# A change to a kernel

A Trainium2 kernel in raw Bass. Each change is traced through the code before it is run; then its result is given, and at the end why.

## The inputs

The reference program's inputs, by name, type and shape:

~~~text
x: float32 [8192, 64]
adj: float32 [8192, 8192]
L0_gnn_weight: float32 [64, 64]
L1_gnn_W1: float32 [64, 64]
L1_gnn_wih1: float32 [192, 64]
L1_gnn_whh1: float32 [192, 64]
L1_gnn_bih1: float32 [192]
L1_gnn_bhh1: float32 [192]
L1_gnn_W2: float32 [64, 64]
L1_gnn_wih2: float32 [192, 64]
L1_gnn_whh2: float32 [192, 64]
L1_gnn_bih2: float32 [192]
L1_gnn_bhh2: float32 [192]
~~~

## The kernel

This version passes the check below.

~~~python
from collections import Counter
from contextlib import ExitStack
import numpy as np
import concourse.bass as bass
from concourse import mybir
from concourse.alu_op_type import AluOpType as ALU
N, C = 8192, 64
P = 128
B = 512
NB = N // B
KT = B // P
EPS = 1e-5
G = 3 * C
SLOTS = 13
BANKS = 4
HOLDS = 5
SUMS = 3
WEIGHTS_LOAD, WEIGHTS_ROW = 60, 4
FIRST = ((15, 16), (12, 15), (8, 12), (0, 8))
US = {"double": 3.46, "single": 1.74, "block": 2.49, "landing": 2.2, "project": 0.6, "turn": 0.65, "gates": 1.55,
      "back": 0.45, "flush": 0.75, "norm": 3.6, "root": 0.5, "h": 0.8, "turned": 1.5, "reset": 0.5, "argument": 0.95,
      "update": 0.95, "keep": 0.95, "tanh": 0.5, "state": 0.95, "y3": 0.5, "halves": 1.0, "hop": 0.2, "begin": 9.0, "inputs": 8.0}
NEVER = 1e9
PRODUCTS = {"A1": (1,), "D1": (1, 2), "B": (2,), "D3": (3, 2), "A3": (3,)}
class Plan:
    def __init__(self):
        self.order = {"pe": [], "dve": [], "act": []}
        self.uses, self.loads, self.groups, self.gates = [], [], [], []
        self.free = {"pe": US["begin"], "dve": 0.0, "act": 0.0}
        self.bank_free = [0.0] * BANKS
        self.slot_free = [0.0] * SLOTS
        self.slot_loads = [0] * SLOTS
        self.slot_last = [None] * SLOTS
        self.dma = US["inputs"]
        self.gates_free = 0.0
        self.issued = 0
        self.known = {2: {}, 3: {}}
        self.held = {}
        self.left = Counter({(p, r): NB for p in (1, 2, 3) for r in range(NB)})
        self.coming, self.steps, self.number = [], [], 0
        self.run()
    def later(self, at, engine, stage, arg, us, then=None):
        self.number += 1
        self.coming.append((at, self.number, engine, stage, arg, us, then))
        self.coming.sort(key=lambda x: x[:2])
    def advance(self, upto):
        while self.coming and self.coming[0][0] <= upto:
            at, _, engine, stage, arg, us, then = self.coming.pop(0)
            end = max(at, self.free[engine]) + us
            self.free[engine] = end
            self.order[engine].append((stage, arg))
            if then:
                then(end + US["hop"])
    def step(self, at, stage, arg):
        self.number += 1
        self.steps.append((at, self.number, stage, arg))
    def ended(self, product, row, at):
        if product == 1:
            self.step(at, "project", row)
        else:
            self.step(at, "gates", self.gates.index((product, row)))
    def opened(self, e, at):
        self.known[3][self.gates[e][1]] = at
        self.gates_free = at
    def do_step(self, at, stage, arg):
        self.order["pe"].append((stage, arg))
        self.free["pe"] = at + US[stage]
        after = self.free["pe"] + US["hop"]
        if stage == "project":
            def h(at):
                self.later(at, "dve", "h", arg, US["h"], lambda at: self.known[2].update({arg: at}))
            self.later(after, "dve", "norm", arg, US["norm"], lambda at: self.later(at, "act", "root", arg, US["root"], h))
        elif stage == "turn":
            self.later(after, "act", "turned", arg, US["turned"])
        elif stage == "back":
            self.later(after, "act", "y3", arg, US["y3"], lambda at: self.opened(arg, at))
        else:
            self.issued += 1
            product, row = self.gates[arg]
            def state(at):
                if product == 2:
                    self.step(at, "back", arg)
                    self.later(at, "act", "halves", arg, US["halves"])
            def update(at):
                done.append(at)
                self.gates_free = max(done) if product == 3 and len(done) == 2 else NEVER
                self.later(at, "dve", "keep", arg, US["keep"])
            def tanh(at):
                done.append(at)
                self.gates_free = max(done) if product == 3 and len(done) == 2 else NEVER
                self.later(at, "act", "tanh", arg, US["tanh"],
                           lambda at: self.later(at, "dve", "state", arg, US["state"] + 0.45 * (product == 3), state))
            done = []
            self.gates_free = NEVER
            self.later(after - 0.3, "act", "update", arg, US["update"], update)
            self.later(after - 0.5, "act", "reset", arg, US["reset"],
                       lambda at: self.later(at, "dve", "argument", arg, US["argument"], tanh))
    def close(self):
        if not self.groups or self.groups[-1]["closed"]:
            return
        g, group = len(self.groups) - 1, self.groups[-1]
        group["closed"] = True
        def flushed(at):
            self.bank_free[g % BANKS] = at
            for product, row in group["ends"]:
                self.ended(product, row, at)
        us = US["flush"] * (1 if group["kind"] == "D" and not group["ends"] else 2)
        self.later(self.free["pe"] + US["hop"], "dve", "flush", g, us, flushed)
    def ready(self, kind, row, k):
        second = self.known[2].get(k, NEVER) if kind in ("D1", "D3", "B") else 0.0
        third = self.known[3].get(k, NEVER) if kind in ("D3", "A3") else 0.0
        if any(p > 1 and self.left[p, row] == 1 for p in PRODUCTS[kind]) and self.issued <= len(self.gates) - SUMS:
            return NEVER
        return max(second, third)
    def use(self, kind, row, k, hold):
        if not self.groups or self.groups[-1]["closed"] or (self.groups[-1]["kind"], self.groups[-1]["row"]) != (kind[0], row):
            self.close()
            self.advance(self.free["pe"])
            bank = len(self.groups) % BANKS
            while self.bank_free[bank] == NEVER:
                self.advance(self.coming[0][0])
            begin, self.bank_free[bank] = max(self.free["pe"], self.bank_free[bank]), NEVER
            self.groups.append({"kind": kind[0], "row": row, "products": PRODUCTS[kind], "closed": False, "ends": []})
        else:
            begin = self.free["pe"]
        group = self.groups[-1]
        if (row, k) in self.held:
            load = self.held.pop((row, k))
            first = False
            slot = self.loads[load]["slot"]
        else:
            slot = min(range(SLOTS), key=lambda s: (self.slot_free[s], s))
            self.dma = max(self.dma, self.slot_free[slot] + US["landing"]) + US["block"]
            begin = max(begin, self.dma + US["hop"])
            load = len(self.loads)
            first = True
            self.loads.append({"block": (row, k), "slot": slot, "turn": self.slot_loads[slot], "after": self.slot_last[slot]})
            self.slot_loads[slot] += 1
        for product in PRODUCTS[kind]:
            self.left[product, row] -= 1
            if not self.left[product, row]:
                group["ends"].append((product, row))
                if product > 1:
                    self.gates.append((product, row))
                    if product == 2:
                        self.do_step(max(self.free["pe"], begin - US["turn"]), "turn", len(self.gates) - 1)
        self.order["pe"].append(("use", len(self.uses)))
        self.uses.append({"kind": kind, "row": row, "k": k, "load": load, "first": first,
                          "group": len(self.groups) - 1, "opens": "last" not in group})
        group["last"] = len(self.uses) - 1
        self.slot_last[slot] = len(self.uses)
        self.free["pe"] = max(begin, self.free["pe"]) + US["double" if kind[0] == "D" else "single"]
        self.slot_free[slot] = NEVER if hold else self.free["pe"]
        if hold:
            self.held[row, k] = load
        if group["ends"]:
            self.close()
    def run(self):
        todo = []
        for r in range(NB):
            column = [("D1", i, r - 1) for i in range(r + 1, NB) if r]
            todo += column * (r == 1) + [("A1", r, k) for k in range(NB - 1, r - 1, -1)] + [("D1", r, r - 1)] * (r > 0)
            todo += [("B", r, r)] + column * (r > 1)
        for r in range(NB - 1, -1, -1):
            todo += [("D3", r, k) for k in range(NB - 1, r, -1)]
            todo += [("A3", i, r + 1 + (r < 2)) for i in range(r + 1 + (r < 2), NB) if r != 1]
        todo += [("A3", i, k) for i in range(NB) for k in (1, 0) if k <= i]
        def due():
            found = [x for x in self.steps if x[0] <= self.free["pe"] and (x[2] != "gates" or self.gates_free <= self.free["pe"])]
            return min(found) if found else None
        while todo or self.coming or self.steps:
            now = self.free["pe"]
            self.advance(now)
            if step := due():
                self.steps.remove(step)
                self.do_step(now, *step[2:])
                continue
            if use := next((x for x in todo if self.ready(*x) <= now), None):
                todo.remove(use)
                self.use(*use, hold=use[0] == "A1" and use[1] == use[2])
                continue
            early = next((x for x in todo if x[0] == "D3" and self.ready("B", *x[1:]) <= now), None)
            if early:
                _, row, k = early
                todo.remove(early)
                todo.insert(next(n for n, x in enumerate(todo) if x[0] == "A3" and x[2] == k), ("A3", row, k))
                self.use("B", row, k, hold=len(self.held) < HOLDS)
                continue
            self.close()
            waits = [x[0] for x in self.steps] + [at for of in self.known.values() for at in of.values()]
            waits += [self.gates_free] + [x[0] for x in self.coming[:1]]
            self.free["pe"] = min((x for x in waits if now < x < NEVER), default=now)
def build(nc, blocks, x, consts_in_, staged_in, out):
    f32 = mybir.dt.float32
    ACT = mybir.ActivationFunctionType
    AX = mybir.AxisListType
    plan = Plan()
    USES, LOADS, GROUPS, GATES = plan.uses, plan.loads, plan.groups, plan.gates
    FIRST_LAYER = {e: sum(p == 2 for p, _ in GATES[:e]) for e, (product, _) in enumerate(GATES) if product == 2}
    HALVES = {GATES[e][1]: i + 1 for i, e in enumerate(arg for stage, arg in plan.order["act"] if stage == "halves")}
    STEPS_TO, steps = {}, 0
    for stage, e in plan.order["dve"]:
        if stage in ("argument", "keep", "state"):
            steps += 1
            STEPS_TO[stage, e] = steps
            steps += stage == "state" and GATES[e][0] == 3
    ctx = ExitStack()
    with ctx:
        def sb(name, shape, dt=f32):
            return ctx.enter_context(nc.sbuf_tensor(name, shape, dt))
        def pb(name, shape):
            return ctx.enter_context(nc.psum_tensor(name, shape, f32))
        def sem(name):
            return ctx.enter_context(nc.semaphore(name))
        raw = sb("raw", [P, SLOTS, KT, B])
        part = sb("part", [P, NB, B])
        x1w = sb("x1w", [P, NB * KT * C + C])
        x1 = x1w[:, :NB * KT * C].rearrange("p (b k c) -> p b k c", b=NB, k=KT)
        y13 = sb("y13", [P, NB, KT, C])
        y2 = sb("y2", [P, NB, KT, C])
        consts = sb("consts", [P, P + 2 * G])
        w0 = [x1w[:C, NB * KT * C:], x1w[C:, NB * KT * C:]]
        ident = consts[:, :P]
        wc = [consts[:, P + i * G:P + (i + 1) * G] for i in range(2)]
        bias = sb("bias", [P, 2, 5])
        agg = sb("agg", [P, B // 2])
        mt_all = sb("mt", [P, SUMS, B])
        mt = [mt_all[:, i, :] for i in range(SUMS)]
        dev = sb("dev", [P, KT, C])
        sq = sb("sq", [P, KT, C])
        st = sb("st", [P, 5, KT])
        r = sb("r", [P, B // 2])
        z = [sb(f"z{i}", [P, B // 2]) for i in range(2)]
        z_off = [sb(f"z_off{i}", [P, B // 2]) for i in range(2)]
        zh = [sb(f"zh{i}", [P, B // 2]) for i in range(2)]
        n = [sb(f"n{i}", [P, B // 2]) for i in range(2)]
        h_new = sb("h_new", [P, B // 2])
        acc = pb("acc", [P, BANKS, B])
        ps = pb("ps", [P, 4, B])
        ps_r, ps_z = ps[:, 0, :B // 2], ps[:, 0, B // 2:]
        ps_nh, ps_y3 = ps[:, 1, :B // 2], ps[:, 1, B // 2:]
        ps_ni = ps[:, 2, :B // 2]
        ps_h, ps_x1 = ps[:, 3, :B // 2], ps[:, 3, B // 2:]
        ps_x = ps[:, 2:, :P]
        ps_f = ps[:, 0, :]
        SIDES = (slice(0, C), slice(C, P))
        def piece(ap, s):
            return ap.rearrange("p (c s n) -> p s c n", s=2, n=P)[:, s, :, :]
        def packed(ap):
            return ap.rearrange("p (c n) -> p c n", n=P)
        def rows_of(batch, first):
            lo, hi = FIRST[batch]
            return part[:, first:first + 4, :].rearrange("p a (k c) -> p (a k) c", c=C)[:, :(hi - lo) * KT, :]
        def x_rows(batch):
            lo, hi = FIRST[batch]
            return x1[:, lo:hi, :, :].rearrange("p a k c -> p (a k) c")
        def y1_rows(batch):
            lo, hi = FIRST[batch]
            return y13[:, lo:hi, :, :].rearrange("p a k c -> p (a k) c")
        def stat(batch, i):
            lo, hi = FIRST[batch]
            at = (batch * 5 + i) * 32
            return part[:, 8:10, :].rearrange("p a b -> p (a b)")[:, at:at + (hi - lo) * KT]
        def spread(batch, i):
            lo, hi = FIRST[batch]
            return stat(batch, i).unsqueeze(2).to_broadcast([P, (hi - lo) * KT, C])
        staged = mt_all[:, :, :].rearrange("p a b -> p (a b)")[:, :8 * C + 12]
        fold_l = staged[:C, :2 * C].rearrange("p (l c) -> p l c", l=2)
        fold_r = staged[:C, 2 * C:8 * C].rearrange("p (l c) -> p l c", l=2)
        bias_raw = staged[:, 8 * C:].rearrange("p (l c) -> p l c", l=2)
        loaded = [sem(f"loaded{s}") for s in range(SLOTS)]
        used = sem("used")
        flush_half = sem("flush_half")
        flushed = sem("flushed")
        x_in = [sem(f"x_in{b}") for b in range(len(FIRST))]
        consts_in = sem("consts_in")
        zeroed = sem("zeroed")
        table_in = sem("table_in")
        bias_step = sem("bias_step")
        folded = sem("folded")
        weights_ready = sem("weights_ready")
        y1_step = sem("y1_step")
        y1_dev = sem("y1_dev")
        y1_sq = sem("y1_sq")
        y1_var = sem("y1_var")
        y1_std = sem("y1_std")
        y1_inv = sem("y1_inv")
        y1_ready = sem("y1_ready")
        e1_agg = sem("e1_agg")
        e1_out = sem("e1_out")
        e1_step = sem("e1_step")
        e1_var = sem("e1_var")
        e1_std = sem("e1_std")
        e1_inv = sem("e1_inv")
        y2_ready = sem("y2_ready")
        g_turn = sem("g_turn")
        g_turned = sem("g_turned")
        g_sum = sem("g_sum")
        g_reset = sem("g_reset")
        g_new = sem("g_new")
        g_r = sem("g_r")
        g_z = sem("g_z")
        g_step = sem("g_step")
        g_arg = sem("g_arg")
        g_n = sem("g_n")
        g_state = sem("g_state")
        g_back = sem("g_back")
        g_halves = sem("g_halves")
        y3_ready = sem("y3_ready")
        stored = sem("stored")
        block = ctx.enter_context(nc.Block())
        CONSTS = 2
        @block.sync
        def _(sp):
            for b, (lo, hi) in enumerate(FIRST):
                end = hi * KT * C if b else NB * KT * C + C
                sp.dma_start(x1w[:, lo * KT * C:end], x[:, lo * KT * C:end]).then_inc(x_in[b], 16)
            for i, load in enumerate(LOADS):
                if i == WEIGHTS_LOAD:
                    sp.dma_start(staged, staged_in).then_inc(consts_in, 16)
                    sp.dma_start(consts[:, :], consts_in_).then_inc(consts_in, 16)
                row, k = load["block"]
                slot = load["slot"]
                if load["after"] is not None:
                    sp.wait_ge(used, load["after"])
                sp.dma_start(raw[:, slot, :, :].rearrange("p k b -> p (k b)"), blocks[row, k, :, :])\
                    .then_inc(loaded[slot], 16)
            for product, row in GATES:
                if product == 3:
                    sp.wait_ge(g_state, GATES.index((product, row)) + 1)
                    sp.dma_start(out[row, :, :], x1[:, row, :, :]).then_inc(stored, 16)
            sp.wait_ge(stored, 16 * NB)
        @block.scalar
        def _(act):
            act.wait_ge(zeroed, 1)
            nc.scalar.activation(st[:, 1, :], st[:, 0, :], ACT.Sqrt).then_inc(table_in, 1)
            def y1_square(b):
                act.wait_ge(y1_dev, b + 1)
                nc.scalar.activation(rows_of(b, 4), rows_of(b, 0), ACT.Square).then_inc(y1_sq, 1)
            def y1_root(b):
                act.wait_ge(y1_var, b + 1)
                nc.scalar.activation(stat(b, 3), stat(b, 2), ACT.Sqrt).then_inc(y1_std, 1)
            for b in range(len(FIRST)):
                y1_square(b)
                y1_root(b)
            def root(row):
                act.wait_ge(e1_var, row + 1)
                nc.scalar.activation(st[:, 3, :], st[:, 2, :], ACT.Sqrt).then_inc(e1_std, 1)
            def turned(e):
                product, row = GATES[e]
                act.wait_ge(g_turn, FIRST_LAYER[e] + 1)
                if e >= SUMS:
                    act.wait_ge(g_state, e - SUMS + 1)
                for s, side in enumerate(SIDES):
                    nc.scalar.copy(piece(mt[e % SUMS][:C, :], s), packed(ps_h[side, :]))
                nc.scalar.copy(x1[:, row, :, :].rearrange("p k c -> p (k c)"), ps_x1).then_inc(g_turned, 1)
            def reset(e):
                act.wait_ge(g_reset, e + 1)
                if e:
                    act.wait_ge(g_arg, e)
                nc.scalar.activation(r[:, :], ps_r, ACT.Sigmoid, bias=bias[:, GATES[e][0] - 2, 0:1]).then_inc(g_r, 1)
            def update(e):
                layer = GATES[e][0] - 2
                act.wait_ge(g_reset, e + 1)
                if e >= 2:
                    act.wait_ge(g_state, e - 1)
                nc.scalar.activation(z[e % 2][:, :], ps_z, ACT.Sigmoid, bias=bias[:, layer, 1:2])
                nc.scalar.activation(z_off[e % 2][:, :], ps_z, ACT.Sigmoid, bias=bias[:, layer, 2:3], scale=-1.0).then_inc(g_z, 1)
            def tanh(e):
                act.wait_ge(g_arg, e + 1)
                nc.scalar.activation(n[e % 2][:, :], n[e % 2][:, :], ACT.Tanh, bias=bias[:, GATES[e][0] - 2, 3:4])\
                    .then_inc(g_n, 1)
            def y3(e):
                act.wait_ge(g_back, FIRST_LAYER[e] + 1)
                nc.scalar.activation(y13[:, GATES[e][1], :, :].rearrange("p k c -> p (k c)"), ps_y3, ACT.Relu)\
                    .then_inc(y3_ready, 1)
            def halves_of_state(e):
                act.wait_ge(g_state, e + 1)
                for s, side in enumerate(SIDES):
                    last = nc.scalar.activation(piece(part[C:, GATES[e][1], :], s), packed(h_new[side, :]), ACT.Relu)
                last.then_inc(g_halves, 1)
            for stage, arg in plan.order["act"]:
                if stage == "root":
                    root(arg)
                elif stage == "turned":
                    turned(arg)
                elif stage == "reset":
                    reset(arg)
                elif stage == "update":
                    update(arg)
                elif stage == "tanh":
                    tanh(arg)
                elif stage == "y3":
                    y3(arg)
                elif stage == "halves":
                    halves_of_state(arg)
        @block.vector
        def _(dve):
            nc.vector.memset(st[:, 0, :], 1.0).then_inc(zeroed, 1)
            Y1_STEPS = 3
            def y1_first(b):
                dve.wait_ge(x_in[b], 16)
                nc.vector.tensor_reduce(stat(b, 0), x_rows(b), AX.X, ALU.add).then_inc(y1_step, 1)
                dve.wait_ge(y1_step, Y1_STEPS * b + 1)
                nc.vector.tensor_scalar(stat(b, 1), stat(b, 0), -1.0 / C, None, ALU.mult).then_inc(y1_step, 1)
                dve.wait_ge(y1_step, Y1_STEPS * b + 2)
                if b:
                    dve.wait_ge(y1_ready, b)
                nc.vector.tensor_tensor(rows_of(b, 0), x_rows(b), spread(b, 1), ALU.add).then_inc(y1_dev, 1)
                dve.wait_ge(y1_sq, b + 1)
                nc.vector.tensor_reduce(stat(b, 0), rows_of(b, 4), AX.X, ALU.add).then_inc(y1_step, 1)
                dve.wait_ge(y1_step, Y1_STEPS * b + 3)
                nc.vector.tensor_scalar(stat(b, 2), stat(b, 0), 1.0 / C, EPS, ALU.mult, ALU.add).then_inc(y1_var, 1)
            def y1_second(b):
                dve.wait_ge(y1_std, b + 1)
                nc.vector.reciprocal(stat(b, 4), stat(b, 3)).then_inc(y1_inv, 1)
                dve.wait_ge(y1_inv, b + 1)
                nc.vector.scalar_tensor_tensor(out=y1_rows(b), in0=rows_of(b, 0), scalar=0.0, in1=spread(b, 4),
                                               op0=ALU.max, op1=ALU.mult).then_inc(y1_ready, 1)
            def weights():
                dve.wait_ge(consts_in, 16 * CONSTS)
                nc.vector.tensor_tensor(bias[:, :, 0:2], bias_raw[:, :, 0:2], bias_raw[:, :, 3:5], ALU.add).then_inc(bias_step, 1)
                nc.vector.tensor_copy(bias[:, :, 3:5], bias_raw[:, :, 2:6:3])
                dve.wait_ge(bias_step, 1)
                nc.vector.tensor_scalar(bias[:, :, 2:3], bias[:, :, 1:2], -1.0, None, ALU.mult)
                dve.wait_ge(folded, 1)
                nc.vector.tensor_copy(wc[0][C:, :], ps_f[C:, :G])
                nc.vector.tensor_copy(wc[1][:C, :], ps_f[:C, :G]).then_inc(weights_ready, 1)
            last_flush = {}
            touched = set()
            halves = Counter()
            def flush(g):
                group = GROUPS[g]
                row, bank = group["row"], acc[:, g % BANKS, :]
                dve.wait_ge(used, group["last"] + 1)
                if row in last_flush:
                    dve.wait_ge(flushed, last_flush[row])
                def target(product, side):
                    if (product, row) not in group["ends"]:
                        return part[side, row, :]
                    if product == 3:
                        return part[side, row, :]
                    e = GATES.index((product, row))
                    if e >= SUMS:
                        dve.wait_ge(g_state, e - SUMS + 1)
                    return mt[e % SUMS][side, :]
                def add(product, side):
                    if product == 1 and (1, row) in group["ends"]:
                        for s, to in enumerate(SIDES):
                            if (product, row) in touched:
                                last = nc.vector.tensor_tensor(packed(agg[to, :]), piece(bank[side, :], s),
                                                               piece(part[side, row, :], s), ALU.add)
                            else:
                                last = nc.vector.tensor_copy(packed(agg[to, :]), piece(bank[side, :], s))
                        return last
                    if (product, row) in touched:
                        return nc.vector.tensor_tensor(target(product, side), bank[side, :], part[side, row, :], ALU.add)
                    return nc.vector.tensor_copy(target(product, side), bank[side, :])
                def add_other(product, side, other):
                    if product == 1 and (1, row) in group["ends"]:
                        for s, to in enumerate(SIDES):
                            last = nc.vector.tensor_tensor(packed(agg[to, :]), piece(bank[other, :], s), packed(agg[to, :]), ALU.add)
                        return last
                    dst = target(product, side)
                    return nc.vector.tensor_tensor(dst, bank[other, :], dst, ALU.add)
                sides = {1: slice(0, C), 2: slice(C, P), 3: slice(0, C)}
                products = group["products"]
                fresh = [p for p in products if (p, row) not in touched]
                if len(products) == 2 and not group["ends"] and len(fresh) in (0, 2):
                    if fresh:
                        last = nc.vector.tensor_copy(part[:, row, :], bank)
                    else:
                        last = nc.vector.tensor_tensor(part[:, row, :], bank, part[:, row, :], ALU.add)
                elif len(products) == 2:
                    for p in products:
                        last = add(p, sides[p])
                else:
                    product, = products
                    side, other = (slice(0, C), slice(C, P))[::1 if product != 2 else -1]
                    halves[0] += 1
                    add(product, side).then_inc(flush_half, 1)
                    dve.wait_ge(flush_half, halves[0])
                    last = add_other(product, side, other)
                last.then_inc(flushed, 1)
                for p in products:
                    touched.add((p, row))
                for product, _ in group["ends"]:
                    dve.wait_ge(flushed, g + 1)
                    dve.sem_inc(e1_agg if product == 1 else g_sum, 1)
                last_flush[row] = g + 1
            E1_STEPS = 6
            def norm(row):
                def step(i, ins):
                    ins.then_inc(e1_step, 1)
                    dve.wait_ge(e1_step, row * E1_STEPS + i)
                if row == 0:
                    dve.wait_ge(table_in, 1)
                dve.wait_ge(e1_out, row + 1)
                x_row = x1[:, row, :, :].rearrange("p (c s) f -> p s c f", s=2)
                step(1, nc.vector.tensor_tensor(x_row, x_row, ps_x.rearrange("p s (c f) -> p s c f", f=C), ALU.add))
                step(2, nc.vector.tensor_reduce(st[:, 0, :], x1[:, row, :, :], AX.X, ALU.add))
                step(3, nc.vector.tensor_scalar(st[:, 1, :], st[:, 0, :], -1.0 / C, None, ALU.mult))
                step(4, nc.vector.tensor_tensor(dev[:, :, :], x1[:, row, :, :],
                                                st[:, 1, :].unsqueeze(2).to_broadcast([P, KT, C]), ALU.add))
                step(5, nc.vector.tensor_tensor(sq[:, :, :], dev[:, :, :], dev[:, :, :], ALU.mult))
                step(6, nc.vector.tensor_reduce(st[:, 0, :], sq[:, :, :], AX.X, ALU.add))
                nc.vector.tensor_scalar(st[:, 2, :], st[:, 0, :], 1.0 / C, EPS, ALU.mult, ALU.add).then_inc(e1_var, 1)
            def h(row):
                dve.wait_ge(e1_std, row + 1)
                nc.vector.reciprocal(st[:, 4, :], st[:, 3, :]).then_inc(e1_inv, 1)
                dve.wait_ge(e1_inv, row + 1)
                nc.vector.scalar_tensor_tensor(out=y2[:, row, :, :], in0=dev[:, :, :], scalar=0.0,
                                               in1=st[:, 4, :].unsqueeze(2).to_broadcast([P, KT, C]),
                                               op0=ALU.max, op1=ALU.mult).then_inc(y2_ready, 1)
            def argument(e):
                bias_nh = bias[:, GATES[e][0] - 2, 4:5]
                dve.wait_ge(g_r, e + 1)
                dve.wait_ge(g_new, e + 1)
                if e >= 2:
                    dve.wait_ge(g_state, e - 1)
                nc.vector.scalar_tensor_tensor(out=n[e % 2][:, :], in0=ps_nh, scalar=bias_nh, in1=r[:, :],
                                               op0=ALU.add, op1=ALU.mult).then_inc(g_step, 1)
                dve.wait_ge(g_step, STEPS_TO["argument", e])
                nc.vector.tensor_tensor(n[e % 2][:, :], n[e % 2][:, :], ps_ni, ALU.add).then_inc(g_arg, 1)
            def keep(e):
                product, row = GATES[e]
                dve.wait_ge(g_z, e + 1)
                if product == 2:
                    old = mt[e % SUMS][:C, :]
                    dve.wait_ge(g_turned, FIRST_LAYER[e] + 1)
                else:
                    old = part[C:, row, :]
                    dve.wait_ge(g_halves, HALVES[row])
                if e >= 2:
                    dve.wait_ge(g_state, e - 1)
                for s, side in enumerate(SIDES):
                    last = nc.vector.tensor_tensor(packed(zh[e % 2][side, :]), packed(z[e % 2][side, :]), piece(old, s), ALU.mult)
                last.then_inc(g_step, 1)
            def state(e):
                product, row = GATES[e]
                dve.wait_ge(g_n, e + 1)
                nc.vector.tensor_tensor(n[e % 2][:, :], n[e % 2][:, :], z_off[e % 2][:, :], ALU.mult).then_inc(g_step, 1)
                dve.wait_ge(g_step, STEPS_TO["state", e])
                if e and GATES[e - 1][0] == 2:
                    dve.wait_ge(g_back, FIRST_LAYER[e - 1] + 1)
                    dve.wait_ge(g_halves, HALVES[GATES[e - 1][1]])
                last = nc.vector.tensor_tensor(h_new[:, :], n[e % 2][:, :], zh[e % 2][:, :], ALU.add)
                if product == 2:
                    last.then_inc(g_state, 1)
                else:
                    last.then_inc(g_step, 1)
                    dve.wait_ge(g_step, STEPS_TO["state", e] + 1)
                    x_row = x1[:, row, :, :].rearrange("p k c -> p (k c)")
                    nc.vector.scalar_tensor_tensor(out=x_row, in0=h_new[:, :], scalar=0.0, in1=x_row,
                                                   op0=ALU.max, op1=ALU.add).then_inc(g_state, 1)
            for b in range(len(FIRST)):
                y1_first(b)
                y1_second(b)
            for stage, arg in plan.order["dve"]:
                if stage == "flush":
                    flush(arg)
                elif stage == "norm":
                    norm(arg)
                elif stage == "h":
                    h(arg)
                    if arg == WEIGHTS_ROW:
                        weights()
                elif stage == "argument":
                    argument(arg)
                elif stage == "keep":
                    keep(arg)
                elif stage == "state":
                    state(arg)
        @block.tensor
        def _(pe):
            def fold():
                pe.wait_ge(consts_in, 16 * CONSTS)
                nc.tensor.matmul(ps_f[C:, :G], fold_l[:, 0, :], fold_r[:, 0, :], start=True, stop=True)
                nc.tensor.matmul(ps_f[:C, :G], fold_l[:, 1, :], fold_r[:, 1, :], start=True, stop=True)\
                    .then_inc(folded, 1)
            seen = {1: 0, 2: 0, 3: 0}
            def operand(product, k):
                if product == 1:
                    need = 1 + next(b for b, (lo, hi) in enumerate(FIRST) if lo <= k < hi)
                    ready = y1_ready
                elif product == 2:
                    need = k + 1
                    ready = y2_ready
                else:
                    need = 1 + [arg for stage, arg in plan.order["act"] if stage == "y3"].index(GATES.index((2, k)))
                    ready = y3_ready
                if need > seen[product]:
                    pe.wait_ge(ready, need)
                    seen[product] = need
            def use(n):
                u = USES[n]
                g = u["group"]
                slot = LOADS[u["load"]]["slot"]
                products = PRODUCTS[u["kind"]]
                bank = acc[:, g % BANKS, :]
                opens, closes = u["opens"], GROUPS[g]["last"] == n
                for p in products:
                    operand(p, u["k"])
                if opens and g >= BANKS:
                    pe.wait_ge(flushed, g - BANKS + 1)
                if u["first"]:
                    pe.wait_ge(loaded[slot], 16 * (LOADS[u["load"]]["turn"] + 1))
                for kt in range(KT):
                    moving = raw[:, slot, kt, :]
                    if len(products) == 2:
                        for half, side in enumerate((slice(0, C), slice(C, P))):
                            last = nc.tensor.matmul(bank[side, :], (y13, y2)[half][:, u["k"], kt, :], moving,
                                                    start=opens and kt == 0, stop=closes and kt == KT - 1)
                    else:
                        half = 1 if products == (2,) else 0
                        side = slice(0, C) if kt % 2 == 0 else slice(C, P)
                        last = nc.tensor.matmul(bank[side, :], (y13, y2)[half][:, u["k"], kt, :], moving,
                                                start=opens and kt < 2, stop=closes and kt >= KT - 2)
                last.then_inc(used, 1)
            def project(row):
                pe.wait_ge(e1_agg, row + 1)
                if row == 0:
                    pe.wait_ge(x_in[0], 16)
                for i in range(KT // 2):
                    for s, side in enumerate(SIDES):
                        last = nc.tensor.matmul(ps_x[:, s, i * C:(i + 1) * C], agg[side, i * P:(i + 1) * P], w0[s],
                                                start=True, stop=True)
                last.then_inc(e1_out, 1)
            def turn(e):
                row = GATES[e][1]
                if FIRST_LAYER[e]:
                    pe.wait_ge(g_turned, FIRST_LAYER[e])
                pe.wait_ge(y2_ready, row + 1)
                for of, to in ((y2, ps_h), (x1, ps_x1)):
                    for c in range(KT // 2):
                        two = of[:, row, 2 * c:2 * c + 2, :].rearrange("p k f -> p (k f)")
                        last = nc.tensor.transpose(to[:, c * P:(c + 1) * P], two, ident)
                last.then_inc(g_turn, 1)
            def gates(e):
                product, row = GATES[e]
                if product == 2:
                    sums, w, of_sum, of_state = mt[e % SUMS], wc[0], SIDES[1], SIDES[0]
                    pe.wait_ge(g_turned, FIRST_LAYER[e] + 1)
                else:
                    sums, w, of_sum, of_state = part[:, row, :], wc[1], SIDES[0], SIDES[1]
                    pe.wait_ge(g_halves, HALVES[row])
                pe.wait_ge(g_sum, e + 1)
                if e == 0:
                    pe.wait_ge(weights_ready, 1)
                if e:
                    pe.wait_ge(g_arg, e)
                    pe.wait_ge(g_z, e)
                    if GATES[e - 1][0] == 2:
                        pe.wait_ge(y3_ready, FIRST_LAYER[e - 1] + 1)
                for s, side in enumerate(SIDES):
                    nc.tensor.matmul(packed(ps_r[side, :]), w[:, :C], piece(sums, s), start=True, stop=True)
                for s, side in enumerate(SIDES):
                    last = nc.tensor.matmul(packed(ps_z[side, :]), w[:, C:2 * C], piece(sums, s), start=True, stop=True)
                last.then_inc(g_reset, 1)
                for s, side in enumerate(SIDES):
                    for of, to in ((of_state, ps_nh), (of_sum, ps_ni)):
                        last = nc.tensor.matmul(packed(to[side, :]), w[of, 2 * C:], piece(sums[of, :], s), start=True, stop=True)
                last.then_inc(g_new, 1)
            def back(e):
                pe.wait_ge(g_state, e + 1)
                for c in range(KT // 2):
                    last = nc.tensor.transpose(ps_y3[:, c * P:(c + 1) * P], h_new[:, c * P:(c + 1) * P], ident)
                last.then_inc(g_back, 1)
            for stage, arg in plan.order["pe"]:
                if stage == "use":
                    use(arg)
                elif stage == "project":
                    project(arg)
                    if arg == WEIGHTS_ROW:
                        fold()
                elif stage == "turn":
                    turn(arg)
                elif stage == "gates":
                    gates(arg)
                elif stage == "back":
                    back(arg)
def kernel(x, adj, L0_gnn_weight, L1_gnn_W1, L1_gnn_wih1, L1_gnn_whh1, L1_gnn_bih1, L1_gnn_bhh1,
           L1_gnn_W2, L1_gnn_wih2, L1_gnn_whh2, L1_gnn_bih2, L1_gnn_bhh2):
    import concourse.bacc as bacc
    from concourse.bass_utils import run_bass_kernel_spmd
    def lay(a):
        return np.ascontiguousarray(np.asarray(a))
    def biases(bih, bhh):
        both = np.concatenate([np.asarray(bih).reshape(3, C), np.asarray(bhh).reshape(3, C)])
        return np.tile(both.T, (2, 1))
    consts = np.zeros((P, P + 2 * G), np.float32)
    consts[:, :P] = np.eye(P, dtype=np.float32)
    consts[:C, P:P + G] = np.asarray(L1_gnn_whh1).T
    consts[C:, P + G:] = np.asarray(L1_gnn_whh2).T
    staged = np.zeros((P, 8 * C + 12), np.float32)
    staged[:C, :C] = np.asarray(L1_gnn_W1).T
    staged[:C, C:2 * C] = np.asarray(L1_gnn_W2).T
    staged[:C, 2 * C:5 * C] = np.asarray(L1_gnn_wih1).T
    staged[:C, 5 * C:8 * C] = np.asarray(L1_gnn_wih2).T
    staged[:, 8 * C:8 * C + 6] = biases(L1_gnn_bih1, L1_gnn_bhh1)
    staged[:, 8 * C + 6:] = biases(L1_gnn_bih2, L1_gnn_bhh2)
    blocks = lay(np.asarray(adj).reshape(NB, B, NB, KT, P).transpose(0, 2, 4, 3, 1)).reshape(NB, NB, P, KT * B)
    arrays = {
        "blocks": blocks,
        "x": lay(np.concatenate([np.asarray(x).reshape(NB, KT, P, C).transpose(2, 0, 1, 3).reshape(P, -1),
                                 np.tile(np.asarray(L0_gnn_weight), (2, 1))], axis=1)),
        "consts": consts,
        "staged": staged,
    }
    nc = bacc.Bacc("TRN2", target_bir_lowering=False, num_devices=1)
    args = [nc.dram_tensor(f"in_{n}", a.shape, mybir.dt.from_np(a.dtype), kind="ExternalInput").ap()
            for n, a in arrays.items()]
    out = nc.dram_tensor("out_x", (NB, P, KT * C), mybir.dt.float32, kind="ExternalOutput").ap()
    build(nc, *args, out)
    r = run_bass_kernel_spmd(nc, [{f"in_{n}": a for n, a in arrays.items()}], core_ids=[0])
    got = r.results[0]["out_x"]
    return got.reshape(NB, 2, C, KT // 2, P).transpose(0, 3, 1, 4, 2).reshape(N, C)
~~~

## The check

Each version is built for the chip and then run in the instruction-level simulator with its race detector on. The run must end, and the outputs must be finite and agree with the reference within bounds. A version can fail by a data race, a semaphore race, a deadlock, NaN or inf, wrong values, a read of memory that it has not written, or a refusal by the build. The simulator fills memory that was never written with NaN and refuses most reads of bytes that still belong to an earlier tile.

## Change 1, to the kernel above

~~~diff
--- before.py
+++ after.py
@@ -15,10 +15,11 @@
 BANKS = 4
 HOLDS = 5
 SUMS = 3
+SQUARE = 32
 WEIGHTS_LOAD, WEIGHTS_ROW = 60, 4
 FIRST = ((15, 16), (12, 15), (8, 12), (0, 8))
-US = {"double": 3.46, "single": 1.74, "block": 2.49, "landing": 2.2, "project": 0.6, "turn": 0.65, "gates": 1.55,
-      "back": 0.45, "flush": 0.75, "norm": 3.6, "root": 0.5, "h": 0.8, "turned": 1.5, "reset": 0.5, "argument": 0.95,
+US = {"double": 3.46, "single": 1.74, "block": 2.49, "landing": 2.2, "project": 0.6, "turn": 0.6, "gates": 1.55,
+      "back": 0.45, "flush": 0.75, "norm": 3.6, "root": 0.5, "h": 0.8, "turned": 2.6, "lay": 0.6, "laid": 3.8, "rest": 30.0, "reset": 0.5, "argument": 0.95,
       "update": 0.95, "keep": 0.95, "tanh": 0.5, "state": 0.95, "y3": 0.5, "halves": 1.0, "hop": 0.2, "begin": 9.0, "inputs": 8.0}
 NEVER = 1e9
 PRODUCTS = {"A1": (1,), "D1": (1, 2), "B": (2,), "D3": (3, 2), "A3": (3,)}
@@ -36,6 +37,7 @@
         self.issued = 0
         self.known = {2: {}, 3: {}}
         self.held = {}
+        self.joins = {}
         self.left = Counter({(p, r): NB for p in (1, 2, 3) for r in range(NB)})
         self.coming, self.steps, self.number = [], [], 0
         self.run()
@@ -58,7 +60,11 @@
         if product == 1:
             self.step(at, "project", row)
         else:
-            self.step(at, "gates", self.gates.index((product, row)))
+            self.joined(self.gates.index((product, row)), at, 1 + (product == 2))
+    def joined(self, e, at, parts):
+        self.joins.setdefault(e, []).append(at)
+        if len(self.joins[e]) == parts:
+            self.step(max(self.joins[e]), "gates", e)
     def opened(self, e, at):
         self.known[3][self.gates[e][1]] = at
         self.gates_free = at
@@ -67,11 +73,13 @@
         self.free["pe"] = at + US[stage]
         after = self.free["pe"] + US["hop"]
         if stage == "project":
+            def known(at):
+                self.known[2][arg] = at
+                self.later(at + US["rest"] * (arg == NB - 1), "dve", "lay", arg, US["lay"],
+                           lambda at: self.later(at, "act", "laid", arg, US["laid"]))
             def h(at):
-                self.later(at, "dve", "h", arg, US["h"], lambda at: self.known[2].update({arg: at}))
+                self.later(at, "dve", "h", arg, US["h"], known)
             self.later(after, "dve", "norm", arg, US["norm"], lambda at: self.later(at, "act", "root", arg, US["root"], h))
-        elif stage == "turn":
-            self.later(after, "act", "turned", arg, US["turned"])
         elif stage == "back":
             self.later(after, "act", "y3", arg, US["y3"], lambda at: self.opened(arg, at))
         else:
@@ -143,7 +151,9 @@
                 if product > 1:
                     self.gates.append((product, row))
                     if product == 2:
-                        self.do_step(max(self.free["pe"], begin - US["turn"]), "turn", len(self.gates) - 1)
+                        def turned(at, e=len(self.gates) - 1):
+                            self.later(at, "act", "turned", e, US["turned"], lambda at: self.joined(e, at, 2))
+                        self.later(max(self.free["pe"], begin - US["hop"]), "dve", "turn", len(self.gates) - 1, US["turn"], turned)
         self.order["pe"].append(("use", len(self.uses)))
         self.uses.append({"kind": kind, "row": row, "k": k, "load": load, "first": first,
                           "group": len(self.groups) - 1, "opens": "last" not in group})
@@ -227,6 +237,7 @@
         mt_all = sb("mt", [P, SUMS, B])
         mt = [mt_all[:, i, :] for i in range(SUMS)]
         dev = sb("dev", [P, KT, C])
+        yt = [sb(f"yt{i}", [P, KT, C]) for i in range(2)]
         sq = sb("sq", [P, KT, C])
         st = sb("st", [P, 5, KT])
         r = sb("r", [P, B // 2])
@@ -238,12 +249,13 @@
         acc = pb("acc", [P, BANKS, B])
         ps = pb("ps", [P, 4, B])
         ps_r, ps_z = ps[:, 0, :B // 2], ps[:, 0, B // 2:]
-        ps_nh, ps_y3 = ps[:, 1, :B // 2], ps[:, 1, B // 2:]
+        ps_nh = ps[:, 1, :B // 2]
         ps_ni = ps[:, 2, :B // 2]
-        ps_h, ps_x1 = ps[:, 3, :B // 2], ps[:, 3, B // 2:]
+        ps_y3 = ps[:, 3, B // 2:]
         ps_x = ps[:, 2:, :P]
         ps_f = ps[:, 0, :]
         SIDES = (slice(0, C), slice(C, P))
+        SQUARES = [slice(i, i + SQUARE) for i in range(0, P, SQUARE)]
         def piece(ap, s):
             return ap.rearrange("p (c s n) -> p s c n", s=2, n=P)[:, s, :, :]
         def packed(ap):
@@ -293,6 +305,8 @@
         e1_std = sem("e1_std")
         e1_inv = sem("e1_inv")
         y2_ready = sem("y2_ready")
+        x_lay = sem("x_lay")
+        x_laid = sem("x_laid")
         g_turn = sem("g_turn")
         g_turned = sem("g_turned")
         g_sum = sem("g_sum")
@@ -347,13 +361,24 @@
                 act.wait_ge(e1_var, row + 1)
                 nc.scalar.activation(st[:, 3, :], st[:, 2, :], ACT.Sqrt).then_inc(e1_std, 1)
             def turned(e):
-                product, row = GATES[e]
                 act.wait_ge(g_turn, FIRST_LAYER[e] + 1)
                 if e >= SUMS:
                     act.wait_ge(g_state, e - SUMS + 1)
-                for s, side in enumerate(SIDES):
-                    nc.scalar.copy(piece(mt[e % SUMS][:C, :], s), packed(ps_h[side, :]))
-                nc.scalar.copy(x1[:, row, :, :].rearrange("p k c -> p (k c)"), ps_x1).then_inc(g_turned, 1)
+                of = yt[FIRST_LAYER[e] % 2][:, :, :].rearrange("p k (h f) -> p k h f", f=SQUARE)
+                to = mt[e % SUMS][:C, :].rearrange("p (k n) -> p k n", k=KT)
+                for h in range(C // SQUARE):
+                    for at in SQUARES:
+                        last = nc.scalar.copy(to[SQUARES[h], :, at], of[at, :, h, :])
+                last.then_inc(g_turned, 1)
+            def laid(row):
+                act.wait_ge(x_lay, row + 1)
+                of = sq[:, :, :].rearrange("p (c s) (h f) -> p s h c f", s=2, f=SQUARE)
+                to = x1[:, row, :, :].rearrange("p k c -> p (k c)").rearrange("p (c n) -> p c n", n=P)
+                for s in range(2):
+                    for h in range(C // SQUARE):
+                        for at in SQUARES:
+                            last = nc.scalar.copy(to[SQUARES[2 * s + h], :, at], of[at, s, h, :, :])
+                last.then_inc(x_laid, 1)
             def reset(e):
                 act.wait_ge(g_reset, e + 1)
                 if e:
@@ -382,6 +407,8 @@
             for stage, arg in plan.order["act"]:
                 if stage == "root":
                     root(arg)
+                elif stage == "laid":
+                    laid(arg)
                 elif stage == "turned":
                     turned(arg)
                 elif stage == "reset":
@@ -502,6 +529,8 @@
                 step(3, nc.vector.tensor_scalar(st[:, 1, :], st[:, 0, :], -1.0 / C, None, ALU.mult))
                 step(4, nc.vector.tensor_tensor(dev[:, :, :], x1[:, row, :, :],
                                                 st[:, 1, :].unsqueeze(2).to_broadcast([P, KT, C]), ALU.add))
+                if row:
+                    dve.wait_ge(x_laid, row)
                 step(5, nc.vector.tensor_tensor(sq[:, :, :], dev[:, :, :], dev[:, :, :], ALU.mult))
                 step(6, nc.vector.tensor_reduce(st[:, 0, :], sq[:, :, :], AX.X, ALU.add))
                 nc.vector.tensor_scalar(st[:, 2, :], st[:, 0, :], 1.0 / C, EPS, ALU.mult, ALU.add).then_inc(e1_var, 1)
@@ -512,6 +541,16 @@
                 nc.vector.scalar_tensor_tensor(out=y2[:, row, :, :], in0=dev[:, :, :], scalar=0.0,
                                                in1=st[:, 4, :].unsqueeze(2).to_broadcast([P, KT, C]),
                                                op0=ALU.max, op1=ALU.mult).then_inc(y2_ready, 1)
+            def lay(row):
+                dve.wait_ge(y2_ready, row + 1)
+                nc.vector.transpose(sq[:, :, :].rearrange("p k c -> p (k c)"),
+                                    x1[:, row, :, :].rearrange("p k c -> p (k c)")).then_inc(x_lay, 1)
+            def turn(e):
+                dve.wait_ge(y2_ready, GATES[e][1] + 1)
+                if FIRST_LAYER[e] >= 2:
+                    dve.wait_ge(g_turned, FIRST_LAYER[e] - 1)
+                nc.vector.transpose(yt[FIRST_LAYER[e] % 2][:, :, :].rearrange("p k c -> p (k c)"),
+                                    y2[:, GATES[e][1], :, :].rearrange("p k c -> p (k c)")).then_inc(g_turn, 1)
             def argument(e):
                 bias_nh = bias[:, GATES[e][0] - 2, 4:5]
                 dve.wait_ge(g_r, e + 1)
@@ -550,6 +589,7 @@
                 else:
                     last.then_inc(g_step, 1)
                     dve.wait_ge(g_step, STEPS_TO["state", e] + 1)
+                    dve.wait_ge(x_laid, row + 1)
                     x_row = x1[:, row, :, :].rearrange("p k c -> p (k c)")
                     nc.vector.scalar_tensor_tensor(out=x_row, in0=h_new[:, :], scalar=0.0, in1=x_row,
                                                    op0=ALU.max, op1=ALU.add).then_inc(g_state, 1)
@@ -565,6 +605,10 @@
                     h(arg)
                     if arg == WEIGHTS_ROW:
                         weights()
+                elif stage == "lay":
+                    lay(arg)
+                elif stage == "turn":
+                    turn(arg)
                 elif stage == "argument":
                     argument(arg)
                 elif stage == "keep":
@@ -626,16 +670,6 @@
                         last = nc.tensor.matmul(ps_x[:, s, i * C:(i + 1) * C], agg[side, i * P:(i + 1) * P], w0[s],
                                                 start=True, stop=True)
                 last.then_inc(e1_out, 1)
-            def turn(e):
-                row = GATES[e][1]
-                if FIRST_LAYER[e]:
-                    pe.wait_ge(g_turned, FIRST_LAYER[e])
-                pe.wait_ge(y2_ready, row + 1)
-                for of, to in ((y2, ps_h), (x1, ps_x1)):
-                    for c in range(KT // 2):
-                        two = of[:, row, 2 * c:2 * c + 2, :].rearrange("p k f -> p (k f)")
-                        last = nc.tensor.transpose(to[:, c * P:(c + 1) * P], two, ident)
-                last.then_inc(g_turn, 1)
             def gates(e):
                 product, row = GATES[e]
                 if product == 2:
@@ -650,8 +684,6 @@
                 if e:
                     pe.wait_ge(g_arg, e)
                     pe.wait_ge(g_z, e)
-                    if GATES[e - 1][0] == 2:
-                        pe.wait_ge(y3_ready, FIRST_LAYER[e - 1] + 1)
                 for s, side in enumerate(SIDES):
                     nc.tensor.matmul(packed(ps_r[side, :]), w[:, :C], piece(sums, s), start=True, stop=True)
                 for s, side in enumerate(SIDES):
@@ -663,6 +695,8 @@
                 last.then_inc(g_new, 1)
             def back(e):
                 pe.wait_ge(g_state, e + 1)
+                if FIRST_LAYER[e]:
+                    pe.wait_ge(y3_ready, FIRST_LAYER[e])
                 for c in range(KT // 2):
                     last = nc.tensor.transpose(ps_y3[:, c * P:(c + 1) * P], h_new[:, c * P:(c + 1) * P], ident)
                 last.then_inc(g_back, 1)
@@ -673,8 +707,6 @@
                     project(arg)
                     if arg == WEIGHTS_ROW:
                         fold()
-                elif stage == "turn":
-                    turn(arg)
                 elif stage == "gates":
                     gates(arg)
                 elif stage == "back":
~~~

### Trace

1. The diff, in order.
   - `SQUARE = 32`. `US` reprices "turn" and "turned" and adds "lay", "laid", "rest".
   - Plan: `joins`/`joined` make a first-layer gate step wait for both its flush and its `turned`. "project" chains `lay` (DVE) then `laid` (ACT) after `h`, with row 15 delayed by 30. "turn" moves from the PE order to the DVE order.
   - Buffers: `yt` gains two [128, 4, 64] tiles. `ps_y3` moves from bank 1 to bank 3. `ps_h` and `ps_x1` go.
   - Semaphores `x_lay`, `x_laid` are added.
   - ACT: `turned` becomes eight copies from `yt`. `laid` is sixteen copies from `sq` into `x1`.
   - DVE: `norm` waits `x_laid` before step 5. `lay`, `turn` are new. The product-3 `state` waits `x_laid`.
   - PE: `turn` is removed. The `y3_ready` wait leaves `gates` and enters `back`.

2. Space. In bytes per partition: raw 106496, part 32768, x1w 16640, y13 and y2 32768, consts 2048, bias 40, agg 1024, mt 6144, dev and sq 2048, st 80, r 1024, the four z/z_off/zh/n pairs 8192, h_new 1024. That is 210296. `yt` adds 2048, giving 212344. The Trainium skill's SBUF page leaves about 208 KiB, or about 212,800. The margin is about 500 bytes, and rounding bias and st up to 32 bytes takes 40 of them. It fits narrowly. The two added semaphores fit.

3. Layout of `turned`. The VectorE page says the transpose handles independent 32×32 blocks, so yt[32i+a, k, 32h+b] = y2[32i+b, k, 32h+a]. The wanted value is mt[32h+a, 128k+32i+b] = y2[32i+b, k, 32h+a]. The copy `to[SQUARES[h], :, at] = of[at, :, h, :]` has shape [32, 4, 32] on both sides and delivers that. Four squares times two h values cover all of `mt[:C]`.

4. Layout of `laid`. With k = 2c+s, the old transpose placed feature f of k at partition 64s+f, column 128c+p. The copy writes `SQUARES[2 * s + h]`, so partition 64s+32h+a, column 128c+32i+b, from sq[32i+a, k, 32h+b] = x1[32i+b, k, 32h+a]. Shapes are [32, 2, 32]. The partition starts are 0, 32, 64, 96 with 32 rows each. The result matches h_new's layout.

5. Does `laid` overwrite x1 while something reads it? The remaining reader before it is `lay`, whose completion is `x_lay`; ACT waits `x_lay >= row + 1`. The PE transposes of x1 are gone. `norm(row)` step 1 was completed through `e1_step`. The product-3 state waits `x_laid >= row + 1`, and rows are laid in order 0 to 15.

6. Can `sq` be overwritten early? For row 0 there is no earlier laid. For row 7, `norm` waits `x_laid >= 7`, so rows 0 to 6 are out of `sq` before step 5. Step 6's read ends before its `e1_step` wait returns, before `lay` writes. The last row has no later norm. The bytes are ordered.

7. Could that new wait deadlock DVE? It needs `lay(row-1)` ahead of `norm(row)` in DVE order. `lay` enters one hop after `h` ends. Early rows have many blocks between projects. The tightest pair is 14 and 15: with row 13 known, D1(14,13), D1(15,13) and A1(15,15) run first. Taking A1(14,14)'s end as 0, project(14) comes near 3.5, norm(14) runs about 4.3 to 7.9, h ends near 9.6, and lay is due near 9.8. A1(15,15) ends no sooner than about 9.3; its flush takes 1.5, then project, so norm(15) is near 12. The 30 delay on lay(15) blocks nothing, since no norm follows and the first product-3 state needs y3 of every row. This order is estimated, not exact, yet has about two microseconds of room.

8. `yt` reuse: for turns 0 and 1 there is no wait. Turn 2 waits `g_turned >= 1`, turn 15 waits `>= 14`; each means the former user of that tile has been copied. Turn times are monotone, since each starts no sooner than the PE's current time, so `g_turn` counts in FIRST_LAYER order. The row's `h` is already queued because the last use needed `known[2]`.

9. `turned(e)` waits `g_state >= e - 2`, needing `tanh(e-3)` ahead of it on ACT. Could a quicker turn pass it? The plan requires gate e-3 issued. Row 11 (e = 4) comes at least nine single uses after row 15, DMA-paced at 2.49, past 20, while gates(1) falls near 12 to 14 and its tanh three later. Later rows need more uses each while a gate cycle stays near 9. The ordering has room; no cycle is found.

10. Gate order under the join: PE needs e in sequence. Flushes and `turned` both finish in order, so their maximum is monotone. Product-3 ends need y3 of row 0, so they follow all first-layer gates.

11. Staged weights share `mt`. Formerly PE order put `turn` behind `fold`. Now DVE's `weights()` waits `folded >= 1` at row 4, and DVE's turn(0) follows after row 15, then `g_turn` releases ACT. Both bias_raw reads are earlier on DVE, a strict FIFO. `turned` cannot overwrite unread weights.

12. The removed `y3_ready` wait in `gates` protected bank 1, where ps_nh and ps_y3 were together. Bank 3 now holds only ps_y3, besides ps_x's 128 columns. Projects and norms are finished before any first-layer sum. `back(e)` waits `y3_ready >= FIRST_LAYER[e]`, so ACT has read the previous result. Banks 0 to 2 are guarded by `g_arg` and `g_z`, which cover ps_r, ps_z, ps_nh and ps_ni. The PSUM page makes a same-bank overlap a collision; none is left.

13. Other removed PE waits: `y2_ready` is repeated by `operand`, and `g_turned` remains in `gates` for product 2. h_new is guarded by `g_back` and `g_halves` in `state`.

14. Forecast: no fault was found. The riskiest access is the rewrite of `sq`, closed by `dve.wait_ge(x_laid, row)`. The residual risks are the simulated engine order and the roughly 450 spare bytes.

Verdict before the run: it passes the check (chance of passing: 77 in 100).

### Result

The version deadlocked.

~~~text
DeadlockException: Deadlock detected!
simulate(): machine quiescent with 22 timeline(s) still parked — deadlock:
  core 0 I-1471: parked on SemWait { wait: SyncWait { sync_type: semaphore, id: 152, ant_name: Some("g_state"), wait_mode: sem_ge_imm, wait_value: Some(1), wait_reg: None }, receive_overhead_ns: 8 }
  core 0 I-3027: parked on SemWait { wait: SyncWait { sync_type: semaphore, id: 152, ant_name: Some("g_state"), wait_mode: sem_ge_imm, wait_value: Some(1), wait_reg: None }, receive_overhead_ns: 7 }
  core 0 I-610: parked on SemWait { wait: SyncWait { sync_type: semaphore, id: 113, ant_name: Some("used"), wait_mode: sem_ge_imm, wait_value: Some(291), wait_reg: None }, receive_overhead_ns: 0 }
[cut]
~~~

## Trying a fix

Two timelines are parked on `g_state` for 1, the post of `state(0)`; another awaits `used` 291. The list is cut, so the engines are only likely: DVE in the flush ending `GATES[3]`, ACT in `turned(3)` or `halves_of_state(0)`. Both `flush` and `turned` await `g_state` >= e - 2. `ready` merely demands that `gates(e - 3)` was issued, although `state(e - 3)` follows `reset`, `argument` and `tanh`. Early `B` uses leave rows 14, 13 and 12 one likely use each after row 15, not nine. The change's `"turned": 2.6`, joined before gates and queued on ACT, delays `tanh(0)`. Flush 3 then precedes `state(0)` on in-order DVE. A repair can admit an ending use only after that state is ordered; counting states protects both consumers, whereas retiming leaves chance.

~~~diff
--- before.py
+++ after.py
@@ -84,7 +84,7 @@
             self.later(after, "act", "y3", arg, US["y3"], lambda at: self.opened(arg, at))
         else:
-            self.issued += 1
             product, row = self.gates[arg]
             def state(at):
+                self.issued += 1
                 if product == 2:
                     self.step(at, "back", arg)
~~~

`state` runs as a callback after its stage enters the DVE order, so `issued` now counts ordered states. Use e cannot end earlier, and `turned(e)` and `flush` therefore follow `tanh(e - 3)` and `state(e - 3)`. Pending gate stages keep the plan advancing. Buffers and semaphore totals stay the same. The new risk is a different order of uses and holds, or a race hidden behind the deadlock, for example around `lay` or the narrow SBUF space; these look covered. Chance of passing: 82 in 100.

The patched version passed the check.

The run bears out the cause: with `issued` counted in `state`, the version passes; the patched version was not run on a chip. The engine attributions remain guesses at cut lines. The patch cures the fault: a closing use waits until `state(e - SUMS)` is ordered. It also holds product-3 closings, more than needed: their sums stay in `part` and their `flush` has no `g_state` wait.

## Why change 1 failed

A wait on an in-order engine must not precede work on that engine that leads to its own increment. Before the change `ready` had the same hole; that the kernel passed shows only that its planned order did not fall into it. By the Trainium skill's PSUM page ScalarE and VectorE queues are strict FIFO, so a chip would hang too (not run).

The trace in hindsight. Step 9 asked the right question, then closed it wrongly. It tested "Row 11 (e = 4)" against gates(1), although the first sum with `e >= SUMS` is e = 3, row 12, which needs tanh(0). With no hold from `ready`, row 12 closes on the sixth early use after row 15 at the latest (1 + 2 + 3), not the tenth. It can close on the third, since of those six only the blocks (14,15), (13,15) and (12,15) need row 15, and `early` can take the other three while row 15 is awaited.

"DMA-paced at 2.49, past 20" assumed no prefetch; blocks already landed allow 1.74 per use, so the third can begin about 3.5 after the first. The estimate also made no allowance for `turned(1)` and `turned(2)`, 2.6 each, which can sit on ACT ahead of reset(0). Nor did it look at the `g_state` wait of the e = 3 flush on DVE.

Step 9 treated "The plan requires gate e-3 issued" as nearly enough. A count from gates(0) at time 0, with the closing use next and DVE and ACT free, shows the inversion. `turned(3)` comes at 1.55 + 0.6 + 0.2 = 2.35. Argument waits behind the turn until 2.15 and ends at 3.1, so tanh(0) comes at 3.3. The verdict in step 14 inherited this.

Step 7 reached a true conclusion by false steps. A1(14,14) and A1(15,15) do not close their rows; D1(14,13) and D1(15,14) come after them in `todo` and do. D1(15,14) needs `known[2][14]`, which is set just as lay(14) is queued, so lay(14) precedes norm(15) by construction and not by two microseconds of room.

To carry over. When a planner fixes each engine's order, check that its readiness test counts the event that the emitted semaphore wait needs, here the queued state and not the issued gates. Test the first index at which that wait exists, especially after a change delays the producer.
